# A change to a kernel

A Trainium2 kernel in Tile. Each change is traced through the code before it is run; then its result is given, and at the end why.

## The inputs

From the reference program:

~~~python
kernel_name = 'mk_prb_d2_jaxref_r8_587b2d'
~~~

The reference program's inputs, by name, type and shape:

~~~text
L0_attn_query: float32 [4, 1024, 128]
L0_attn_key: float32 [4, 256, 128]
L0_attn_value: float32 [4, 256, 128]
L0_attn_in_proj_weight: float32 [384, 128]
L0_attn_out_proj_weight: float32 [128, 128]
L0_ffn_w_gate: float32 [352, 128]
L0_ffn_w_up: float32 [352, 128]
L0_ffn_w_down: float32 [128, 352]
L1_attn_Wq: float32 [128, 128]
L1_attn_Wk: float32 [128, 128]
L1_attn_Wv: float32 [128, 128]
L1_attn_Wo: float32 [128, 128]
L1_attn_bo: float32 [128]
L1_attn_Wconv: float32 [128, 128, 3]
L1_ffn_gate_w: float32 [128, 8]
L1_ffn_bias: float32 [8]
L1_ffn_up_w: float32 [8, 128, 512]
L1_ffn_up_b: float32 [8, 512]
L1_ffn_down_w: float32 [8, 512, 128]
L1_ffn_down_b: float32 [8, 128]
L1_ffn_sw_up: float32 [128, 512]
L1_ffn_sb_up: float32 [512]
L1_ffn_sw_down: float32 [512, 128]
L1_ffn_sb_down: float32 [128]
~~~

## The kernel

This version passes the check below. Parts that the changes do not touch are left out, as marked.

~~~python
from contextlib import ExitStack
import concourse.bass as bass
import concourse.tile as tile
from concourse import mybir
from concourse._compat import with_exitstack
from concourse.masks import make_identity
F32 = mybir.dt.float32
I32 = mybir.dt.int32
BF = mybir.dt.bfloat16
AF = mybir.ActivationFunctionType
ALU = mybir.AluOpType
AX = mybir.AxisListType
PSUM = bass.MemoryType.PSUM
P = 128
NEG = -1e30
EPS = 1e-5
class Stream:
    def __init__(self, gen, total):
        self.gen, self.total, self.done, self.live = gen, total, 0.0, True
    def step(self):
        try:
            self.done += next(self.gen) or 0.0
        except StopIteration:
            self.live = False
def weave(*streams):
    streams = [s for s in streams if s is not None]
    while True:
        live = [s for s in streams if s.live]
        if not live:
            return
        min(live, key=lambda s: s.done / s.total).step()
@with_exitstack
def block_kernel(ctx: ExitStack, tc: tile.TileContext, a: dict, out: bass.AP):
    nc = tc.nc
    x_in = a["L0_attn_query"]
    B, T, E = x_in.shape
    H = 16
    D = E // H
    G = 4
    NT = T // P
# ... lines 41 to 58 stand in the diff
    count = [0]
    def mk(pool, shape, dtype, tag):
        count[0] += 1
        return pool.tile(shape, dtype, tag=tag, name=f"{tag}_{count[0]}")
    def const(shape, dtype, tag):
        return mk(cp, shape, dtype, tag)
    def big():
        return mk(p_big, [P, 2, 512], F32, "big")
    def misc():
        return mk(p_misc, [P, 512], F32, "misc")
    ident = const([P, P], F32, "ident")
    make_identity(nc, ident)
    identb = const([P, P], BF, "identb")
    nc.vector.tensor_copy(identb, ident)
    def mask(tag, width, base, step, cm):
        m = const([P, width], BF, tag)
        nc.gpsimd.memset(m, 0.0)
        nc.gpsimd.affine_select(
            out=m, in_=m, pattern=[[step, width]], compare_op=ALU.is_ge,
            fill=NEG, base=base, channel_multiplier=cm,
        )
        return m
    m0_q = mask("m0_q", P, 0, -1, 1)
    m1_q = [mask(f"m1_q{r}", 48, r, -3, 1) for r in range(3)]
    eps_c = const([P, NT, 1], F32, "eps_c")
# ... lines 84 to 91 stand in the diff
    VW = D + 1
    vaugs = []
    for layer, nkt in ((0, NT), (1, -(-TK1 // P))):
        pair = []
        for i in range(2):
            v = const([P, nkt, H * VW + 32], F32, f"vaug{layer}{i}")
            nc.vector.memset(v, 0.0)
            nc.vector.memset(
                v[:, :, : H * VW].rearrange("p j (h r) -> p j h r", r=VW)[:, :, :, D : D + 1], 1.0
            )
            pair.append(v)
        vaugs.append(pair)
    NSQ, NSK = 4, 3
    sqs, sks = [], []
    for i in range(NSQ):
        t_ = const([P, G, 512], BF, f"sq{i}")
        nc.vector.memset(t_, 0.0)
        sqs.append(t_)
    for i in range(NSK):
        t_ = const([P, G, T], BF, f"sk{i}")
        nc.vector.memset(t_, 0.0)
        nc.vector.memset(t_[96:99], 1.0)
        sks.append(t_)
    def load_x(b):
        x = const([P, NT, E], F32, f"x{b}")
        nc.sync.dma_start(out=x, in_=x_in[b].rearrange("(t p) e -> p t e", p=P))
        return x
    xs = [load_x(b) for b in range(B)]
    nat_in = mk(ring, [P, 3, E], F32, "ring")
    nc.sync.dma_start(out=nat_in, in_=a["L0_attn_in_proj_weight"].rearrange("(s p) e -> p s e", p=P))
    nat_wg = mk(ring, [P, 3, E], F32, "ring")
    nat_wu = mk(ring, [P, 3, E], F32, "ring")
    for nat, src in ((nat_wg, a["L0_ffn_w_gate"]), (nat_wu, a["L0_ffn_w_up"])):
        nc.sync.dma_start(out=nat[:, 0:2, :], in_=src[0:256, :].rearrange("(s p) e -> p s e", p=P))
# ... lines 126 to 153 stand in the diff
        return ps[:cols, :rows]
    def plain_w(tag, src):
        w = const([P, E], F32, tag)
        nc.vector.tensor_copy(w, transposed(src, P, P))
        return w
    def quant(dst, src, npart, nb):
        sc = mk(w2, [P, nb], F32, "qsc")[:npart]
        rs = mk(w2, [P, nb], F32, "qrs")[:npart]
        m = mk(w1, [P, nb, 16], F32, "qm")[:npart]
        mi = m.bitcast(I32)
        nc.vector.tensor_reduce(sc, src, axis=AX.X, op=ALU.max, apply_absolute_value=True)
        nc.vector.tensor_scalar(sc, sc, 1.0 / 6.0, 1e-12, ALU.mult, ALU.max)
        nc.vector.reciprocal(rs, sc)
        nc.vector.tensor_scalar(rs, rs, 1.0 - 2.0**-22, None, ALU.mult)
        nc.vector.tensor_tensor(dst, src, rs.unsqueeze(2).to_broadcast([npart, nb, 16]), ALU.mult)
        nc.vector.tensor_scalar(
            mi, dst.bitcast(I32), 0x7F800000, 0x00400000, ALU.bitwise_and, ALU.bitwise_or
        )
        nc.vector.tensor_scalar(m, m, 1.5, None, ALU.max)
        nc.vector.scalar_tensor_tensor(dst, dst, 2.0**-22, m, ALU.mult, ALU.add)
        nc.vector.tensor_tensor(dst, dst, m, ALU.subtract)
        nc.vector.scalar_tensor_tensor(
            dst, dst, 2.0**22, sc.unsqueeze(2).to_broadcast([npart, nb, 16]), ALU.mult, ALU.mult
        )
    def blocks(ap):
        return ap.rearrange("p (n k) -> p n k", k=16)
# ... lines 180 to 182 left out
    wgu = [const([P, INTER], F32, "wg"), const([P, INTER], F32, "wu")]
    for w, nat in zip(wgu, (nat_wg, nat_wu)):
        r = INTER - 256
        full = blocks(nat[:, 0:2, :].rearrange("p s e -> p (s e)"))
        quant(full, full, P, 16)
        quant(blocks(nat[:r, 2, :]), blocks(nat[:r, 2, :]), r, 8)
        for s, (i0, n) in enumerate(ICH):
            nc.scalar.copy(w[:, i0 : i0 + n], transposed(nat[:n, s, :], n, P))
    wd = const([P, len(ICH), E], F32, "wd")
    quant(blocks(nat_wd), blocks(nat_wd), P, INTER // 16)
    for s, (i0, n) in enumerate(ICH):
        nc.scalar.copy(wd[:n, s, :], transposed(nat_wd[:, i0 : i0 + n], P, n))
    def load_nat(name):
        nat = mk(ring, [P, E], F32, "ring")
# ... lines 197 to 201 left out
    wv1 = plain_w("wv1", load_nat("L1_attn_Wv"))
    wo1 = plain_w("wo1", load_nat("L1_attn_Wo"))
    nat_conv = mk(ring, [P, E, 3], F32, "ring")
    nc.sync.dma_start(out=nat_conv, in_=a["L1_attn_Wconv"])
# ... lines 206 to 222 stand in the diff
            nc.vector.bn_aggr(mv[:, t, :], st[:, t, :])
        nc.gpsimd.tensor_tensor(rstd, mv[:, :, 1:2], eps_c, ALU.add)
        nc.gpsimd.tensor_tensor(rstd, rstd, mhalf, ALU.pow)
        for t in range(NT):
            nc.vector.tensor_scalar(
                xn[:, t, :], x[:, t, :], mv[:, t, 0:1], rstd[:, t, :], ALU.subtract, ALU.mult
            )
        return xn
    def transpose_tokens(dst, src):
        for q in range(NT // 4):
            ps = misc()
            for t in range(4):
# ... lines 235 to 248 stand in the diff
            self.tk = TK1 if layer else T
            self.vis = Causal1() if layer else Causal0()
            self.vaug = vaugs[layer][b % 2]
            self.sk = {}
            self.ons = None
        def project(self, wq, wk, wv, srcq, srck):
# ... lines 255 to 279 stand in the diff
                for s_, (j, kp) in enumerate(kts):
                    nc.tensor.matmul(
                        ps[:kp, s_ * P : (s_ + 1) * P], srck[:, j * P : j * P + kp], wv,
                        start=True, stop=True,
                    )
                for kp in (P, kts[-1][1]) if kts[-1][1] < P else (P,):
                    some = [(s_, j) for s_, (j, n) in enumerate(kts) if n == kp]
                    s0, j1, n = some[0][0], some[0][1], len(some)
                    nc.vector.tensor_copy(
                        self.vaug[:kp, j1 : j1 + n, : H * VW].rearrange(
                            "p j (h r) -> p j h r", r=VW
                        )[:, :, :, 0:D],
                        ps[:kp, s0 * P : (s0 + n) * P].rearrange("p (j h d) -> p j h d", h=H, d=D),
                    )
                yield 1
    class Causal0:
        def by_query(self, i):
            return (i + 1) * P, i * P, m0_q
        def by_key(self, c):
            for j in range(4 * c + 4):
                q0 = max(c * 512, j * P)
                yield j, P, q0, P if j >= 4 * c else 0, 0, -1
    class Causal1:
# ... lines 303 to 315 left out
    class Unit:
        def __init__(self, ph, g, c):
            self.ph, self.g, self.c = ph, g, c
        def load(self):
            ph, g, c = self.ph, self.g, self.c
# ... lines 321 to 344 left out
        def maxima(self):
            sq, sk, c = self.sq, self.sk, self.c
            neg = mk(w2, [P, G, 4], F32, "neg")
            for t in range(4):
                kc, k0, m = self.ph.vis.by_query(4 * c + t)
                nh = 4 if kc <= 256 else 2 if kc <= 512 else 1
                for h0 in range(0, G, nh):
# ... lines 352 to 358 left out
                    for hh in range(nh):
                        h = h0 + hh
                        lhs = sq[:96, h, t * P : (t + 1) * P]
                        for n0 in range(0, kc, 512):
                            n1 = min(n0 + 512, kc)
# ... lines 364 to 370 left out
                    nc.vector.tensor_reduce(
                        neg[:, h0 : h0 + nh, t : t + 1], pv_[:, :, :kc],
                        axis=AX.X, op=ALU.max, negate=True,
# ... lines 374 to 377 left out
            flat = neg.rearrange("p h t -> p (h t)")
# ... lines 379 to 391 left out
        def weighted(self):
            ph, g, c, sq, sk = self.ph, self.g, self.c, self.sq, self.sk
            pv = mk(p_pv, [P, 512], F32, "pv")
            keys = list(ph.vis.by_key(c))
            def front(key):
                j, kp, q0, w, base, cm = key
# ... lines 398 to 400 left out
                for h0 in range(0, G, nh):
# ... lines 402 to 405 left out
                    for hh in range(nh):
                        nc.tensor.matmul(
                            ps[:kp, hh, :n], sk[:, h0 + hh, j * P : j * P + kp],
                            sq[:, h0 + hh, q0 - c * 512 : 512], start=True, stop=True,
                        )
                    nc.scalar.activation(pr[:kp, :, :n], ps[:kp, :, :n], AF.Exp, scale=SCALE)
                    if w:
                        nc.gpsimd.affine_select(
                            out=pr[:kp, :, :w], in_=pr[:kp, :, :w], pattern=[[0, nh], [1, w]],
                            compare_op=ALU.is_ge, fill=0.0, base=base, channel_multiplier=cm,
                        )
                    out_ += [pr[:, hh, :] for hh in range(nh)]
                    yield nh * n
                queue.append((key, out_))
            def back(key, prs):
                j, kp, q0, w, base, cm = key
                n = (c + 1) * 512 - q0
                for h in range(G):
                    h9 = (g * G + h) * VW
                    nc.tensor.matmul(
                        pv[32 * h : 32 * h + 32, q0 - c * 512 : 512],
                        ph.vaug[:kp, j, h9 : h9 + 32], prs[h][:kp, :n],
# ... lines 428 to 430 left out
            for key in keys:
                yield from front(key)
                if len(queue) > 1:
                    back(*queue.pop(0))
            while queue:
                back(*queue.pop(0))
# ... lines 437 to 443 stand in the diff
                    ps[:, t * P : (t + 1) * P], osb[:, t * P : (t + 1) * P], ident
                )
            v = ps.rearrange("p (t h r) -> p t h r", r=32, h=G)
            rs = mk(w2, [P, 4, G, 1], F32, "rsum")
            nc.vector.reciprocal(rs, v[:, :, :, D : D + 1])
            nc.vector.tensor_tensor(
                ph.ons[:, 4 * c : 4 * c + 4, 4 * g : 4 * g + 4, :],
                v[:, :, :, 0:D], rs.to_broadcast([P, 4, G, D]), ALU.mult,
            )
            yield 0
            if g == G - 1:
                self.finish()
        def finish(self):
            ph, c = self.ph, self.c
            wo = wo1 if ph.layer else wo0
            x = xs[ph.b]
            ps = misc()
            for t in range(4):
                nc.tensor.transpose(
                    ps[:, t * P : (t + 1) * P],
                    ph.ons[:, 4 * c + t, :, :].rearrange("p h d -> p (h d)"), ident,
                )
            oT = mk(w2, [P, 512], F32, "osb")
            nc.scalar.copy(oT, ps)
            ps = misc()
            for t in range(4):
                nc.tensor.matmul(
                    ps[:, t * P : (t + 1) * P], oT[:, t * P : (t + 1) * P], wo, start=True, stop=True
                )
# ... lines 473 to 506 stand in the diff
            yield 1
            for t in (tp, tp + 1):
                ps = misc()
                hq = mk(w2, [P, len(ICH), P], F32, "hq")
                for s, (i0, n) in enumerate(ICH):
                    nc.tensor.transpose(ps[:n, s * P : (s + 1) * P], hh[:, t % 2, i0 : i0 + n], ident)
                full = INTER // P
                nc.scalar.copy(hq[:, :full, :], ps[:, : full * P].rearrange("p (s q) -> p s q", q=P))
                n = ICH[-1][1]
                nc.scalar.copy(hq[:n, full, :], ps[:n, full * P : (full + 1) * P])
                ps = misc()
                for s, (i0, n) in enumerate(ICH):
                    nc.tensor.matmul(
                        ps[:, :E], hq[:n, s, :], wd[:n, s, :], start=s == 0, stop=s == len(ICH) - 1
# ... lines 521 to 536 stand in the diff
        x3 = xnT[:, : 3 * n].rearrange("p (n r) -> p n r", r=3)
        for r in range(3):
            nc.tensor.matmul(ps[:, :n], wconv[:, r, :], x3[:, :, r], start=r == 0, stop=r == 2)
        nc.vector.tensor_copy(kt[:, 0:1], xnT[:, 0:1])
# ... lines 541 to 645 stand in the diff
    order = [ph0[0], ph0[1], ph1[0], ph0[2], ph1[1], ph0[3], ph1[2], ph1[3]]
    units = [Unit(ph, g, c) for ph in order for g in range(G) for c in range(NC)]
    N, LEAD, U = len(units), 2, G * NC
    where = {id(ph): i * U for i, ph in enumerate(order)}
# ... lines 650 to 673 stand in the diff
            best = None
            for s in main:
                if s.live and (best is None or s.done / s.total < best[0]):
                    best = (s.done / s.total, s)
            for n0, n1, s in side:
                if s.live:
                    f = s.done / s.total * (n1 - n0 + 1) - (n - n0)
                    if (f < 1.0 or n >= n1) and (best is None or f < best[0]):
                        best = (f, s)
# ... lines 683 to 692 stand in the diff
    import concourse.bacc as _bacc
    import concourse.tile as _tile
    from concourse import mybir as _mybir
    from concourse.bass_utils import run_bass_kernel_spmd as _run
    nc = _bacc.Bacc("TRN2", target_bir_lowering=False, num_devices=1)
    arrays, args = {}, {}
# ... lines 699 to 709 stand in the diff
        block_kernel(tc, args, out)
    r = _run(nc, [arrays], core_ids=[0])
    return r.results[0]["out_0_dram"]
~~~

## The check

Each version is built for the chip and then run in the instruction-level simulator with its race detector on. The run must end, and the outputs must be finite and agree with the reference within bounds. A version can fail by a data race, a semaphore race, a deadlock, NaN or inf, wrong values, a read of memory that it has not written, or a refusal by the build. The simulator fills memory that was never written with NaN and refuses most reads of bytes that still belong to an earlier tile. Tile gives a tile its slot at its first write; tiles of one tag take their slots in the order in which the code first writes them, while other ready work may be reordered; a deadlock over slots is found when the kernel is built.

## Change 1, to the kernel above

~~~diff
--- before.py
+++ after.py
@@ -41,18 +41,26 @@
     NC = T // 512
     INTER = a["L0_ffn_w_gate"].shape[0]
     TK1 = (T - 3) // 3 + 2
-    NE = a["L1_ffn_up_w"].shape[0]
-    IE = a["L1_ffn_up_w"].shape[2]
+    NE = a["L1_ffn_gate_w"].shape[1]
+    IE = a["L1_ffn_sw_up"].shape[1]
     NI = IE // P
     ICH = [(i, min(P, INTER - i)) for i in range(0, INTER, P)]
     SCALE = float(D) ** -0.5
+    WROW = a["wall"].shape[1]
+    GROUPS = [(0, 1), (2, 3)]
+    ntiles = lambda nb: (2 * T * nb + NE * (P - 1)) // P
+    MAXT = max(ntiles(len(g_)) for g_ in GROUPS)
     cp = ctx.enter_context(tc.tile_pool(name="const", bufs=1))
     w1 = ctx.enter_context(tc.tile_pool(name="w1", bufs=1))
     w2 = ctx.enter_context(tc.tile_pool(name="w2", bufs=2))
     ring = ctx.enter_context(tc.tile_pool(name="ring", bufs=4))
-    wst = ctx.enter_context(tc.tile_pool(name="wst", bufs=B))
-    dram = ctx.enter_context(tc.tile_pool(name="dram", bufs=2, space=bass.MemoryType.DRAM))
-    dramw = ctx.enter_context(tc.tile_pool(name="dramw", bufs=B, space=bass.MemoryType.DRAM))
+    xk = ctx.enter_context(tc.tile_pool(name="xk", bufs=2))
+    spl = ctx.enter_context(tc.tile_pool(name="spl", bufs=6))
+    gp = ctx.enter_context(tc.tile_pool(name="gp", bufs=1))
+    wring = ctx.enter_context(tc.tile_pool(name="wring", bufs=5))
+    hring = ctx.enter_context(tc.tile_pool(name="hring", bufs=4))
+    dram = ctx.enter_context(tc.tile_pool(name="dram", bufs=3, space=bass.MemoryType.DRAM))
+    dram1 = ctx.enter_context(tc.tile_pool(name="dram1", bufs=1, space=bass.MemoryType.DRAM))
     p_big = ctx.enter_context(tc.tile_pool(name="p_big", bufs=3, space=PSUM))
     p_misc = ctx.enter_context(tc.tile_pool(name="p_misc", bufs=1, space=PSUM))
     p_pv = ctx.enter_context(tc.tile_pool(name="p_pv", bufs=1, space=PSUM))
@@ -84,8 +92,19 @@
     nc.gpsimd.memset(eps_c, EPS)
     mhalf = const([P, NT, 1], F32, "mhalf")
     nc.gpsimd.memset(mhalf, -0.5)
-    ones_row = const([1, P], F32, "ones_row")
-    nc.gpsimd.memset(ones_row, 1.0)
+    ones_b = const([P, P], BF, "ones_b")
+    nc.vector.memset(ones_b, 1.0)
+    below = const([P, P], BF, "below")
+    nc.gpsimd.affine_select(
+        out=below, in_=ones_b, pattern=[[1, P]], compare_op=ALU.is_gt,
+        fill=0.0, base=0, channel_multiplier=-1,
+    )
+    zrow = const([P, 1, P], F32, "zrow")
+    nc.vector.memset(zrow, 0.0)
+    iota_p = const([P, 1], F32, "iota_p")
+    nc.gpsimd.iota(iota_p, [[0, 1]], base=0, channel_multiplier=1, allow_small_or_imprecise_dtypes=True)
+    iota_j = const([P, MAXT], F32, "iota_j")
+    nc.gpsimd.iota(iota_j, [[1, MAXT]], base=0, channel_multiplier=0, allow_small_or_imprecise_dtypes=True)
     rev = const([P, NT, NE], F32, "rev")
     for e in range(NE):
         nc.gpsimd.memset(rev[:, :, e : e + 1], float(NE - e))
@@ -126,28 +145,18 @@
         nc.sync.dma_start(out=nat[: INTER - 256, 2, :], in_=src[256:INTER, :])
     nat_wd = mk(ring, [P, INTER], F32, "ring")
     nc.sync.dma_start(out=nat_wd, in_=a["L0_ffn_w_down"])
-    upw = const([P, NE + 1, IE], F32, "upw")
-    downw = const([P, NE + 1, NI, E], F32, "downw")
-    nc.gpsimd.dma_start(out=upw[:, NE, :], in_=a["L1_ffn_sw_up"])
-    nc.gpsimd.dma_start(out=downw[:, NE, :, :], in_=a["L1_ffn_sw_down"].rearrange("(c p) h -> p c h", p=P))
-    for e in range(0, NE, 4):
-        nc.gpsimd.dma_start(
-            out=upw[:, e : e + 4, :], in_=a["L1_ffn_up_w"][e : e + 4].rearrange("e h i -> h e i")
-        )
-    for e in range(0, NE, 4):
-        nc.gpsimd.dma_start(
-            out=downw[:, e : e + 4, :, :].rearrange("p e c h -> p (e c) h"),
-            in_=a["L1_ffn_down_w"][e : e + 4].rearrange("e (c p) h -> p (e c) h", p=P),
-        )
+    s_up = const([P, IE], F32, "s_up")
+    s_down = const([P, NI, E], F32, "s_down")
+    nc.gpsimd.dma_start(out=s_up, in_=a["L1_ffn_sw_up"])
+    nc.gpsimd.dma_start(out=s_down, in_=a["L1_ffn_sw_down"].rearrange("(c p) h -> p c h", p=P))
     gate_w = const([P, NE], F32, "gate_w")
     nc.sync.dma_start(out=gate_w, in_=a["L1_ffn_gate_w"])
-    gate_b = const([1, NE], F32, "gate_b")
-    nc.sync.dma_start(out=gate_b, in_=a["L1_ffn_bias"].unsqueeze(0))
+    gate_b = const([NE, 1], F32, "gate_b")
+    nc.sync.dma_start(out=gate_b, in_=a["L1_ffn_bias"].unsqueeze(1))
     bo_bc = const([P, E], F32, "bo_bc")
     nc.sync.dma_start(out=bo_bc, in_=a["L1_attn_bo"].unsqueeze(0).to_broadcast([P, E]))
-    db9 = const([NE + 1, E], F32, "db9")
-    nc.sync.dma_start(out=db9[0:NE, :], in_=a["L1_ffn_down_b"])
-    nc.sync.dma_start(out=db9[NE : NE + 1, :], in_=a["L1_ffn_sb_down"].unsqueeze(0))
+    sb_bc = const([P, E], F32, "sb_bc")
+    nc.sync.dma_start(out=sb_bc, in_=a["L1_ffn_sb_down"].unsqueeze(0).to_broadcast([P, E]))
     def transposed(src, rows, cols):
         ps = misc()
         nc.tensor.transpose(ps[:cols, :rows], src, ident[:rows, :rows])
@@ -206,17 +215,15 @@
     wconv = const([P, 3, E], F32, "wconv")
     for r in range(3):
         nc.vector.tensor_copy(wconv[:, r, :], transposed(nat_conv[:, :, r], P, P))
-    NB = (NE + 1) * NI
-    nat_ub = mk(ring, [NB, P], F32, "ring")
-    nc.sync.dma_start(out=nat_ub[0 : NE * NI, :], in_=a["L1_ffn_up_b"].rearrange("e (c p) -> (e c) p", p=P))
-    nc.sync.dma_start(out=nat_ub[NE * NI : NB, :], in_=a["L1_ffn_sb_up"].rearrange("(c p) -> c p", p=P))
-    upb = const([P, NB], F32, "upb")
-    nc.vector.tensor_copy(upb, transposed(nat_ub, NB, P))
-    def layernorm(x):
+    nat_ub = mk(ring, [NI, P], F32, "ring")
+    nc.sync.dma_start(out=nat_ub, in_=a["L1_ffn_sb_up"].rearrange("(c p) -> c p", p=P))
+    s_ub = const([P, NI], F32, "s_ub")
+    nc.vector.tensor_copy(s_ub, transposed(nat_ub, NI, P))
+    def layernorm(x, pool, tag):
         st = mk(w1, [P, NT, 6], F32, "lnst")
         mv = mk(w1, [P, NT, 2], F32, "lnmv")
         rstd = mk(w1, [P, NT, 1], F32, "lnrs")
-        xn = mk(w2, [P, NT, E], F32, "xn")
+        xn = mk(pool, [P, NT, E], F32, tag)
         for t in range(NT):
             nc.vector.bn_stats(st[:, t, :], x[:, t, :])
         for t in range(NT):
@@ -235,14 +242,15 @@
                 nc.tensor.transpose(ps[:, t * P : (t + 1) * P], src[:, 4 * q + t, :], ident)
             nc.scalar.copy(dst[:, q * 512 : (q + 1) * 512], ps)
             yield 1
-    def split3(ps, n, tag):
-        s = mk(w1, [P, 3, T], BF, tag)
-        r = mk(w1, [P, T], F32, "resid")
-        nc.scalar.copy(s[:, 0, :n], ps)
-        nc.vector.tensor_tensor(r[:, :n], ps, s[:, 0, :n], ALU.subtract)
-        nc.scalar.copy(s[:, 1, :n], r[:, :n])
-        nc.vector.tensor_tensor(s[:, 2, :n], r[:, :n], s[:, 1, :n], ALU.subtract)
-        return s
+    def split3(ps, n, dst, parts):
+        r = mk(w1, [P, 512], F32, "resid")[:, :n]
+        sp = [mk(spl, [P, 512], BF, "spl")[:, :n] for _ in range(3)]
+        nc.scalar.copy(sp[0], ps)
+        nc.vector.tensor_tensor(r, ps, sp[0], ALU.subtract)
+        nc.scalar.copy(sp[1], r)
+        nc.vector.tensor_tensor(sp[2], r, sp[1], ALU.subtract)
+        for i in range(parts):
+            nc.sync.dma_start(out=dst(i), in_=sp[i % 3])
     class Phase:
         def __init__(self, layer, b):
             self.layer, self.b = layer, b
@@ -255,25 +263,15 @@
             tk = self.tk
             self.drq = mk(dram, [H, 3, D, T], BF, "drq")
             self.drk = mk(dram, [H, 5, D, T], BF, "drk")
-            ps = big()
-            for c in range(NC):
-                nc.tensor.matmul(
-                    ps[:, c, :], wq, srcq[:, c * 512 : (c + 1) * 512], start=True, stop=True
-                )
-            s = split3(ps.rearrange("p c n -> p (c n)"), T, "qsplit")
-            for i in range(3):
-                nc.sync.dma_start(out=self.drq[:, i], in_=s[:, i, :])
-            yield 1
-            ps = big()
-            for c0 in range(0, tk, 512):
-                n = min(512, tk - c0)
-                nc.tensor.matmul(
-                    ps[:, c0 // 512, :n], wk, srck[:, c0 : c0 + n], start=True, stop=True
-                )
-            s = split3(ps.rearrange("p c n -> p (c n)")[:, :tk], tk, "ksplit")
-            for i in range(5):
-                nc.sync.dma_start(out=self.drk[:, i, :, :tk], in_=s[:, i % 3, :tk])
-            yield 1
+            for w, src, n_all, dr, parts in (
+                (wq, srcq, T, self.drq, 3), (wk, srck, tk, self.drk, 5)
+            ):
+                for c0 in range(0, n_all, 512):
+                    n = min(512, n_all - c0)
+                    ps = misc()
+                    nc.tensor.matmul(ps[:, :n], w, src[:, c0 : c0 + n], start=True, stop=True)
+                    split3(ps[:, :n], n, lambda i: dr[:, i, :, c0 : c0 + n], parts)
+                    yield 1
             for j0 in range(0, tk, 512):
                 ps = misc()
                 kts = [(j, min(P, tk - j * P)) for j in range(j0 // P, min(j0 // P + 4, -(-tk // P)))]
@@ -437,7 +435,7 @@
             osb = mk(w2, [P, 512], F32, "osb")
             nc.scalar.copy(osb, pv)
             if ph.ons is None:
-                ph.ons = mk(w2, [P, NT, H, D], F32, "on")
+                ph.ons = mk(w1, [P, NT, H, D], F32, "on")
             ps = misc()
             for t in range(4):
                 nc.tensor.transpose(
@@ -473,34 +471,33 @@
             xc = x[:, 4 * c : 4 * c + 4, :].rearrange("p t e -> p (t e)")
             nc.vector.tensor_tensor(xc, xc, ps, ALU.add)
     def before0(ph, state):
-        xn = layernorm(xs[ph.b])
+        xn = layernorm(xs[ph.b], w2, "xn")
         state["xn"] = xn
         yield 1
-        xnT = mk(w2, [P, T], F32, "xnT")
+        xnT = mk(w1, [P, T], F32, "xnT")
         yield from transpose_tokens(xnT, xn)
         yield from ph.project(wq0, wk0, wv0, xnT, xnT)
     def ffn0(b, state):
         x, xn = xs[b], state["xn"]
-        xq = mk(w1, [P, NT, E], F32, "xq")
         flat = blocks(xn.rearrange("p t e -> p (t e)"))
-        quant(blocks(xq.rearrange("p t e -> p (t e)")), flat, P, T // 16)
+        for i in range(2):
+            half = flat[:, i * T // 32 : (i + 1) * T // 32, :]
+            quant(half, half, P, T // 32)
         yield 1
-        xqT = mk(w2, [P, T], F32, "xnT")
-        yield from transpose_tokens(xqT, xq)
+        xqT = mk(w1, [P, T], F32, "xqT")
+        yield from transpose_tokens(xqT, xn)
         for tp in range(0, NT, 2):
-            hh = mk(w2, [P, 2, INTER], F32, "hh")
+            hh = mk(w1, [P, 2, INTER], F32, "hh")
             for t in (tp, tp + 1):
                 ps = big()
                 for s in range(2):
                     nc.tensor.matmul(
                         ps[:, s, :INTER], xqT[:, t * P : (t + 1) * P], wgu[s], start=True, stop=True
                     )
-                sg = mk(w2, [P, INTER], F32, "sg")
-                nc.scalar.activation(sg, ps[:, 0, :INTER], AF.Tanh, scale=0.5)
-                nc.vector.scalar_tensor_tensor(sg, sg, 1.0, ps[:, 0, :INTER], ALU.add, ALU.mult)
-                nc.vector.scalar_tensor_tensor(
-                    hh[:, t % 2, :], sg, 0.5, ps[:, 1, :INTER], ALU.mult, ALU.mult
-                )
+                h = hh[:, t % 2, :]
+                nc.scalar.activation(h, ps[:, 0, :INTER], AF.Tanh, scale=0.5)
+                nc.vector.scalar_tensor_tensor(h, h, 1.0, ps[:, 0, :INTER], ALU.add, ALU.mult)
+                nc.vector.scalar_tensor_tensor(h, h, 0.5, ps[:, 1, :INTER], ALU.mult, ALU.mult)
                 yield 1
             hb = blocks(hh.rearrange("p t i -> p (t i)"))
             quant(hb, hb, P, 2 * INTER // 16)
@@ -521,16 +518,15 @@
                     )
                 nc.vector.tensor_tensor(x[:, t, :], x[:, t, :], ps[:, :E], ALU.add)
                 yield 1
-    def before1(ph, state):
+    def before1(ph, state, grp):
         x = xs[ph.b]
-        xn = layernorm(x)
+        xn = layernorm(x, xk, "xn2")
+        state["xn2"] = xn
         nc.gpsimd.tensor_tensor(x, x, bo_bc.unsqueeze(1).to_broadcast([P, NT, E]), ALU.add)
         yield 1
-        xnT = mk(w2, [P, T], F32, "xnT")
+        xnT = mk(w1, [P, T], F32, "xn2T")
         yield from transpose_tokens(xnT, xn)
         state["xn2T"] = xnT
-        state["xd"] = mk(dramw, [P, T], F32, "xd")
-        nc.sync.dma_start(out=state["xd"], in_=xnT)
         kt = mk(w1, [P, TK1], F32, "ktmp")
         ps = misc()
         n = TK1 - 1
@@ -541,105 +537,237 @@
         nc.vector.tensor_copy(kt[:, 1:TK1], ps[:, :n])
         yield 1
         yield from ph.project(wq1, wk1, wv1, xnT, kt)
-        yield from routing(state)
-    def routing(state):
+        yield from grp.route(ph.b, xnT)
+    class Group:
+        def __init__(self, batches):
+            self.batches = batches
+            self.nt = nt = NT * len(batches)
+            self.tiles = ntiles(len(batches))
+            self.o = mk(gp, [P, 2, nt, NE], F32, "g_o")
+            self.w = mk(gp, [P, 2, nt, 1], F32, "g_w")
+            self.m = mk(gp, [P, nt + 1, NE], BF, "g_m")
+            nc.gpsimd.memset(self.m[:, nt, :], 0.0)
+            self.xs = mk(dram1, [self.tiles * P, E], F32, f"xs{batches[0]}")
+            self.ys = mk(dram1, [self.tiles * P, E], F32, f"ys{batches[0]}")
+            nc.gpsimd.dma_start(
+                out=self.xs.rearrange("(t p) e -> p t e", p=P),
+                in_=zrow.to_broadcast([P, self.tiles, E]),
+            )
+        def route(self, b, xnT):
+            t0 = NT * self.batches.index(b)
+            ps = misc()
+            for c in range(NC):
+                pg = big()[:NE, 0, :]
+                nc.tensor.matmul(
+                    pg, gate_w, xnT[:, c * 512 : (c + 1) * 512], start=True, stop=True
+                )
+                sT = mk(w1, [P, 512], F32, "resid")[:NE]
+                nc.scalar.activation(sT, pg, AF.Sigmoid, bias=gate_b)
+                for t in range(4):
+                    nc.tensor.transpose(
+                        ps[:, (4 * c + t) * NE : (4 * c + t + 1) * NE],
+                        sT[:, t * P : (t + 1) * P], ident[:NE, :NE],
+                    )
+            shape = [P, NT, NE]
+            s = mk(w1, shape, F32, "rt_s")
+            nc.vector.tensor_copy(s, ps[:, : NT * NE].rearrange("p (t e) -> p t e", e=NE))
+            yield 1
+            m1, m2 = (self.w[:, k, t0 : t0 + NT, :] for k in range(2))
+            o1, o2 = (self.o[:, k, t0 : t0 + NT, :] for k in range(2))
+            top = mk(w1, [P, NT, 1], F32, "rt_top")
+            s2 = mk(w1, shape, F32, "rt_s2")
+            def first_largest(dst, m, v):
+                nc.vector.tensor_reduce(m, v, axis=AX.X, op=ALU.max)
+                nc.vector.tensor_tensor(dst, v, m.to_broadcast(shape), ALU.is_equal)
+                nc.vector.tensor_tensor(dst, dst, rev, ALU.mult)
+                nc.vector.tensor_reduce(top, dst, axis=AX.X, op=ALU.max)
+                nc.vector.tensor_tensor(dst, dst, top.to_broadcast(shape), ALU.is_equal)
+            first_largest(o1, m1, s)
+            nc.vector.scalar_tensor_tensor(s2, o1, -4.0, s, ALU.mult, ALU.add)
+            first_largest(o2, m2, s2)
+            nc.vector.tensor_tensor(self.m[:, t0 : t0 + NT, :], o1, o2, ALU.add)
+            nc.vector.scalar_tensor_tensor(top, m1, 1e-6, m2, ALU.add, ALU.add)
+            nc.vector.reciprocal(top, top)
+            nc.vector.tensor_tensor(m1, m1, top, ALU.mult)
+            nc.vector.tensor_tensor(m2, m2, top, ALU.mult)
+            yield 1
+        def plan(self):
+            nt, nj = self.nt, self.tiles
+            ps = misc()[:, : (nt + 1) * NE].rearrange("p (t e) -> p t e", e=NE)
+            nc.tensor.matmul(ps, below, self.m, start=True, stop=False)
+            for t in range(nt):
+                nc.tensor.matmul(
+                    ps[:, t + 1 :, :], ones_b,
+                    self.m[:, t : t + 1, :].to_broadcast([P, nt - t, NE]),
+                    start=False, stop=t == nt - 1,
+                )
+            yield 1
+            ni = mk(w1, [P, NE], I32, "pl_ni")
+            nf = mk(w1, [P, NE], F32, "pl_nf")
+            en = mk(w1, [P, 1, NE], F32, "pl_en")
+            nc.vector.tensor_scalar(ni, ps[:, nt, :], float(P - 1), None, ALU.add)
+            nc.vector.tensor_scalar(ni, ni, 7, None, ALU.arith_shift_right)
+            nc.vector.tensor_copy(nf, ni)
+            nc.vector.tensor_copy(en[:, :, 0], nf[:, 0:1])
+            for e in range(1, NE):
+                nc.vector.tensor_tensor(en[:, :, e], en[:, :, e - 1], nf[:, e : e + 1], ALU.add)
+            st = mk(w1, [P, 1, NE], F32, "pl_st")
+            nc.vector.tensor_tensor(st[:, 0, :], en[:, 0, :], nf, ALU.subtract)
+            slot = mk(w1, [P, nt, NE], F32, "pl_slot")
+            nc.vector.scalar_tensor_tensor(
+                slot, st.to_broadcast([P, nt, NE]), float(P), ps[:, :nt, :], ALU.mult, ALU.add
+            )
+            self.rows = mk(gp, [P, 2, nt], I32, "g_rows")
+            row = mk(w1, [P, nt, 1], F32, "pl_row")
+            for k in range(2):
+                nc.vector.tensor_tensor(self.o[:, k], self.o[:, k], slot, ALU.mult)
+                nc.vector.tensor_reduce(row, self.o[:, k], axis=AX.X, op=ALU.add)
+                nc.vector.tensor_copy(self.rows[:, k, :], row[:, :, 0])
+            cmp = mk(w1, [P, MAXT, NE], F32, "ktmp")[:, :nj]
+            ex = mk(w1, [P, MAXT, 1], F32, "pl_ex")[:, :nj]
+            nc.vector.tensor_tensor(
+                cmp, iota_j[:, :nj].unsqueeze(2).to_broadcast([P, nj, NE]),
+                en.to_broadcast([P, nj, NE]), ALU.is_ge,
+            )
+            nc.vector.tensor_reduce(ex, cmp, axis=AX.X, op=ALU.add)
+            nc.vector.tensor_scalar(ex, ex, float(NE - 1), float(P), ALU.min, ALU.mult)
+            self.wrows = mk(gp, [P, MAXT], I32, "g_wrows")
+            nc.vector.tensor_scalar(self.wrows[:, :nj], ex[:, :, 0], iota_p, None, ALU.add)
+            yield 1
+        def scatter(self, states):
+            for bi, b in enumerate(self.batches):
+                xn = states[b]["xn2"]
+                for t in range(NT):
+                    for k in range(2):
+                        i = nc.gpsimd.indirect_dma_start(
+                            out=self.xs,
+                            out_offset=bass.IndirectOffsetOnAxis(
+                                ap=self.rows[:, k, bi * NT + t : bi * NT + t + 1], axis=0
+                            ),
+                            in_=xn[:, t, :], in_offset=None,
+                        )
+                        tc.declare_no_dep(i.ins, group=f"sc{self.batches[0]}", reason="no two tokens share a row")
+                        tc.add_to_no_dep_group(f"sc{self.batches[0]}", i.ins)
+                    if t % 4 == 3:
+                        yield 1
+        def experts(self):
+            for j0 in range(0, self.tiles, 4):
+                nj = min(4, self.tiles - j0)
+                xg = mk(w2, [P, 4, E], F32, "xg")
+                nc.sync.dma_start(
+                    out=xg[:, :nj, :],
+                    in_=self.xs[j0 * P : (j0 + nj) * P].rearrange("(t p) e -> p t e", p=P),
+                )
+                ws = []
+                for j in range(j0, j0 + nj):
+                    w = mk(wring, [P, WROW], F32, "wexp")
+                    nc.gpsimd.indirect_dma_start(
+                        out=w, out_offset=None, in_=a["wall"],
+                        in_offset=bass.IndirectOffsetOnAxis(ap=self.wrows[:, j : j + 1], axis=0),
+                    )
+                    ws.append(w)
+                ps = misc()
+                for t in range(nj):
+                    nc.tensor.transpose(ps[:, t * P : (t + 1) * P], xg[:, t, :], ident)
+                xT = mk(w2, [P, 4, P], F32, "xgT")
+                nc.vector.tensor_copy(
+                    xT[:, :nj, :], ps[:, : nj * P].rearrange("p (t n) -> p t n", n=P)
+                )
+                yield 1
+                hs = []
+                for t0 in range(0, nj, 2):
+                    pu = big()
+                    for t in range(t0, min(t0 + 2, nj)):
+                        for c in range(NI):
+                            nc.tensor.matmul(
+                                pu[:, t - t0, c * P : (c + 1) * P],
+                                ws[t][:, c * P : (c + 1) * P], xT[:, t, :], start=True, stop=True,
+                            )
+                        h = mk(hring, [P, NI, P], F32, "hact")
+                        for c in range(NI):
+                            nc.scalar.activation(
+                                h[:, c, :], pu[:, t - t0, c * P : (c + 1) * P], AF.Gelu,
+                                bias=ws[t][:, 2 * IE + c : 2 * IE + c + 1],
+                            )
+                        hs.append(h)
+                ps = misc()
+                y = mk(w2, [P, 4, E], F32, "xg")
+                for t in range(nj):
+                    for c in range(NI):
+                        nc.tensor.matmul(
+                            ps[:, t * P : (t + 1) * P], hs[t][:, c, :],
+                            ws[t][:, IE + c * P : IE + (c + 1) * P],
+                            start=c == 0, stop=c == NI - 1,
+                        )
+                    nc.vector.tensor_tensor(
+                        y[:, t, :], ps[:, t * P : (t + 1) * P], ws[t][:, 2 * IE + NI :], ALU.add
+                    )
+                nc.sync.dma_start(
+                    out=self.ys[j0 * P : (j0 + nj) * P].rearrange("(t p) e -> p t e", p=P),
+                    in_=y[:, :nj, :],
+                )
+                yield 1
+        def combine(self, b, state):
+            x = xs[b]
+            acc = mk(w1, [P, NT, E], F32, "acc")
+            nc.sync.dma_start(out=acc, in_=state["acc"])
+            bi = self.batches.index(b)
+            for t in range(NT):
+                for k in range(2):
+                    yk = mk(w2, [P, E], F32, "yk")
+                    i = bi * NT + t
+                    nc.gpsimd.indirect_dma_start(
+                        out=yk, out_offset=None, in_=self.ys,
+                        in_offset=bass.IndirectOffsetOnAxis(ap=self.rows[:, k, i : i + 1], axis=0),
+                    )
+                    nc.vector.scalar_tensor_tensor(
+                        acc[:, t, :], yk, self.w[:, k, i, :], acc[:, t, :], ALU.mult, ALU.add
+                    )
+                if t % 2 == 1:
+                    yield 1
+            mx = mk(w1, [P, NT, 1], F32, "mx")
+            nc.vector.tensor_reduce(mx, acc, axis=AX.X, op=ALU.max, apply_absolute_value=True)
+            nc.vector.tensor_scalar(mx, mx, 0.1, 1e-6, ALU.mult, ALU.add)
+            nc.vector.reciprocal(mx, mx)
+            nc.vector.tensor_scalar(mx, mx, 0.1, None, ALU.mult)
+            for t in range(NT):
+                nc.vector.scalar_tensor_tensor(
+                    acc[:, t, :], acc[:, t, :], mx[:, t, :], x[:, t, :], ALU.mult, ALU.add
+                )
+            nc.sync.dma_start(out=out[b].rearrange("(t p) e -> p t e", p=P), in_=acc)
+            yield 1
+    def shared(state):
         xnT = state["xn2T"]
-        ps = misc()
-        for t in range(NT):
-            dst = ps[:, t * NE : (t + 1) * NE]
-            nc.tensor.matmul(dst, xnT[:, t * P : (t + 1) * P], gate_w, start=True, stop=False)
-            nc.tensor.matmul(dst, ones_row, gate_b, start=False, stop=True)
-        shape = [P, NT, NE]
-        s = mk(w1, shape, F32, "rt_s")
-        nc.scalar.activation(s, ps[:, : NT * NE].rearrange("p (t e) -> p t e", e=NE), AF.Sigmoid)
-        m1 = mk(w1, [P, NT, 1], F32, "rt_m1")
-        m2 = mk(w1, [P, NT, 1], F32, "rt_m2")
-        top = mk(w1, [P, NT, 1], F32, "rt_top")
-        o1 = mk(w1, shape, F32, "rt_o1")
-        o2 = mk(w1, shape, F32, "rt_o2")
-        s2 = mk(w1, shape, F32, "rt_s2")
-        def first_largest(dst, m, v):
-            nc.vector.tensor_reduce(m, v, axis=AX.X, op=ALU.max)
-            nc.vector.tensor_tensor(dst, v, m.to_broadcast(shape), ALU.is_equal)
-            nc.vector.tensor_tensor(dst, dst, rev, ALU.mult)
-            nc.vector.tensor_reduce(top, dst, axis=AX.X, op=ALU.max)
-            nc.vector.tensor_tensor(dst, dst, top.to_broadcast(shape), ALU.is_equal)
-        first_largest(o1, m1, s)
-        nc.vector.scalar_tensor_tensor(s2, o1, -4.0, s, ALU.mult, ALU.add)
-        first_largest(o2, m2, s2)
-        nc.vector.tensor_tensor(o1, o1, o2, ALU.add)
-        nc.vector.tensor_tensor(o1, o1, s, ALU.mult)
-        nc.vector.scalar_tensor_tensor(m1, m1, 1e-6, m2, ALU.add, ALU.add)
-        nc.vector.reciprocal(m1, m1)
-        w9 = mk(wst, [P, NT, NE + 1], F32, "w9")
-        nc.gpsimd.memset(w9[:, :, NE : NE + 1], 1.0)
-        nc.vector.tensor_tensor(w9[:, :, 0:NE], o1, m1.to_broadcast(shape), ALU.mult)
-        ps = big()
-        for t in range(NT):
-            nc.tensor.transpose(
-                ps[: NE + 1, t // 4, (t % 4) * P : (t % 4 + 1) * P], w9[:, t, :], ident
+        state["acc"] = mk(dram, [P, NT, E], F32, "acc")
+        for c2 in range(NC):
+            hs = []
+            for i0 in range(0, NI, 2):
+                ps = big()
+                for i in range(2):
+                    nc.tensor.matmul(
+                        ps[:, i, :], s_up[:, (i0 + i) * P : (i0 + i + 1) * P],
+                        xnT[:, c2 * 512 : (c2 + 1) * 512], start=True, stop=True,
+                    )
+                for i in range(2):
+                    h = mk(hring, [P, NI, P], F32, "hact").rearrange("p c n -> p (c n)")
+                    nc.scalar.activation(
+                        h, ps[:, i, :], AF.Gelu, bias=s_ub[:, i0 + i : i0 + i + 1]
+                    )
+                    hs.append(h)
+            ps = misc()
+            for t in range(4):
+                for i in range(NI):
+                    nc.tensor.matmul(
+                        ps[:, t * P : (t + 1) * P], hs[i][:, t * P : (t + 1) * P],
+                        s_down[:, i, :], start=i == 0, stop=i == NI - 1,
+                    )
+            acc = mk(w2, [P, 4, E], F32, "xg")
+            nc.vector.tensor_tensor(
+                acc, ps.rearrange("p (t e) -> p t e", e=E),
+                sb_bc.unsqueeze(1).to_broadcast([P, 4, E]), ALU.add,
             )
-        w9T = mk(w1, [P, T], F32, "resid")[: NE + 1]
-        nc.vector.tensor_copy(w9T, ps[: NE + 1].rearrange("p c n -> p (c n)"))
-        drw = mk(dramw, [NE + 1, T], F32, "drw")
-        nc.sync.dma_start(out=drw, in_=w9T)
-        state["w9"], state["w9T"] = w9, drw
-        yield 1
-    def experts(b, state):
-        x, w9 = xs[b], state["w9"]
-        xnT = mk(w2, [P, T], F32, "xnT")
-        nc.sync.dma_start(out=xnT, in_=state["xd"])
-        w9T = mk(w1, [P, T], F32, "resid")[: NE + 1]
-        nc.sync.dma_start(out=w9T, in_=state["w9T"])
-        acc = mk(w2, [P, NT, E], F32, "xn")
-        for e in [NE, *range(NE)]:
-            hs = []
-            for ic in range(NI):
-                ps = big()
-                for c in range(NC):
-                    nc.tensor.matmul(
-                        ps[:, c, :], upw[:, e, ic * P : (ic + 1) * P],
-                        xnT[:, c * 512 : (c + 1) * 512], start=True, stop=True,
-                    )
-                h = mk(ring, [P, T], F32, "ring")
-                col = e * NI + ic
-                nc.scalar.activation(
-                    h, ps.rearrange("p c n -> p (c n)"), AF.Gelu, bias=upb[:, col : col + 1]
-                )
-                hs.append(h)
-                yield 1
-            ps = big()
-            po = ps.rearrange("p c (t e) -> p (c t) e", e=E)
-            for t in range(NT):
-                for ic in range(NI):
-                    nc.tensor.matmul(
-                        po[:, t, :], hs[ic][:, t * P : (t + 1) * P], downw[:, e, ic, :],
-                        start=ic == 0, stop=ic == NI - 1 and e < NE,
-                    )
-                if e == NE:
-                    nc.tensor.matmul(
-                        po[:, t, :], w9T[:, t * P : (t + 1) * P], db9, start=False, stop=True
-                    )
-                if t % 4 == 3:
-                    yield 1
-            if e == NE:
-                nc.vector.tensor_copy(acc, po)
-            else:
-                for t in range(NT):
-                    nc.vector.scalar_tensor_tensor(
-                        acc[:, t, :], po[:, t, :], w9[:, t, e : e + 1], acc[:, t, :], ALU.mult, ALU.add
-                    )
+            nc.sync.dma_start(out=state["acc"][:, 4 * c2 : 4 * c2 + 4, :], in_=acc)
             yield 1
-        mx = mk(w1, [P, NT, 1], F32, "mx")
-        nc.vector.tensor_reduce(mx, acc, axis=AX.X, op=ALU.max, apply_absolute_value=True)
-        nc.vector.tensor_scalar(mx, mx, 0.1, 1e-6, ALU.mult, ALU.add)
-        nc.vector.reciprocal(mx, mx)
-        nc.vector.tensor_scalar(mx, mx, 0.1, None, ALU.mult)
-        for t in range(NT):
-            nc.vector.scalar_tensor_tensor(
-                acc[:, t, :], acc[:, t, :], mx[:, t, :], x[:, t, :], ALU.mult, ALU.add
-            )
-        nc.sync.dma_start(out=out[b].rearrange("(t p) e -> p t e", p=P), in_=acc)
     st0, st1 = [{} for _ in range(B)], [{} for _ in range(B)]
     ph0 = [Phase(0, b) for b in range(B)]
     ph1 = [Phase(1, b) for b in range(B)]
@@ -650,24 +778,51 @@
     fillers = []
     def filler(n0, n1, gen, total):
         fillers.append((n0, n1, Stream(gen, float(total))))
+    groups = []
     for b in range(1, B):
         w = where[id(ph0[b])]
-        filler(max(0, w - 7), w - 2, before0(ph0[b], st0[b]), 7)
+        filler(max(0, w - 7), w - 2, before0(ph0[b], st0[b]), 9)
     for b in range(B):
         w = where[id(ph0[b])]
         filler(w, w + 7, ffn0(b, st0[b]), 23)
-        w = where[id(ph1[b])]
-        filler(w - 6 if b < 3 else w - 6, w - 2, before1(ph1[b], st1[b]), 10)
+    def group_of(b):
+        for g_ in groups:
+            if b in g_.batches:
+                return g_
+        groups.append(Group(next(bs for bs in GROUPS if b in bs)))
+        return groups[-1]
+    def block1(b):
+        yield from before1(ph1[b], st1[b], group_of(b))
+        yield from shared(st1[b])
+    def plan(bs):
+        grp = group_of(bs[0])
+        yield from grp.plan()
+        yield from grp.scatter(st1)
+    def experts(bs):
+        yield from group_of(bs[0]).experts()
+    def combine(b):
+        yield from group_of(b).combine(b, st1[b])
+    for b in range(B):
+        w0 = where[id(ph0[b])] + 10
+        filler(w0, min(where[id(ph1[b])] - 2, w0 + 5), block1(b), 12)
+    filler(25, 26, plan((0, 1)), 6)
+    filler(27, 45, experts((0, 1)), 20)
+    filler(43, 46, combine(0), 5)
+    filler(46, 48, combine(1), 5)
+    filler(55, 55, plan((2, 3)), 6)
+    filler(56, 65, experts((2, 3)), 20)
+    filler(66, 66, combine(2), 5)
+    filler(67, 67, combine(3), 5)
     for _ in before0(ph0[0], st0[0]):
         pass
     units[0].load()
-    for n in range(N + LEAD):
+    for n in range(N + LEAD + 2):
         if n + 1 < N:
             units[n + 1].load()
         main = []
         if n < N:
             main.append(Stream(units[n].maxima(), units[n].max_total()))
-        if n >= LEAD:
+        if LEAD <= n < N + LEAD:
             main.append(Stream(units[n - LEAD].weighted(), units[n - LEAD].exp_total()))
         side = [f for f in fillers if f[0] <= n and f[2].live]
         while True:
@@ -683,10 +838,10 @@
             if best is None:
                 break
             best[1].step()
-    for b in range(B):
-        for _ in experts(b, st1[b]):
-            pass
+    for n0, n1, s in fillers:
+        assert not s.live and s.done == s.total, (n0, n1, s.done, s.total)
 _UNUSED = ("L0_attn_key", "L0_attn_value")
+_STACKED = ("L1_ffn_up_w", "L1_ffn_down_w", "L1_ffn_up_b", "L1_ffn_down_b")
 _OUT = ((4, 1024, 128), "float32")
 def kernel(**inputs):
     import numpy as _np
@@ -699,11 +854,28 @@
     for name, v in inputs.items():
         if name in _UNUSED:
             continue
+        if name in _STACKED:
+            continue
         v = _np.ascontiguousarray(v)
         arrays[f"in_{name}_dram"] = v
         args[name] = nc.dram_tensor(
             f"in_{name}_dram", v.shape, _mybir.dt.from_np(v.dtype), kind="ExternalInput"
         ).ap()
+    uw, dw, ub, db = (_np.asarray(inputs[n]) for n in _STACKED)
+    ne, h, i = uw.shape
+    wall = _np.concatenate(
+        [
+            uw.reshape(ne, h, 128, i // 128).transpose(0, 1, 3, 2).reshape(ne * 128, i),
+            dw.reshape(ne * 128, i // 128 * h),
+            ub.reshape(ne * 128, i // 128),
+            _np.repeat(db, 128, axis=0),
+        ],
+        axis=1,
+    )
+    arrays["in_wall_dram"] = wall
+    args["wall"] = nc.dram_tensor(
+        "in_wall_dram", wall.shape, _mybir.dt.from_np(wall.dtype), kind="ExternalInput"
+    ).ap()
     shape, dtype = _OUT
     out = nc.dram_tensor("out_0_dram", shape, _mybir.dt.from_np(_np.dtype(dtype)), kind="ExternalOutput").ap()
     with _tile.TileContext(nc) as tc:
~~~

### Trace

1. The diff in order.
 - Sizes: `NE`, `IE`, `WROW`, `GROUPS`, `ntiles`, `MAXT`; pools `xk`(2), `spl`(6), `gp`(1), `wring`(5), `hring`(4), `dram`(3), `dram1`(1).
 - Constants: `ones_b`, `below`, `zrow`, `iota_p`, `iota_j`, `s_up`, `s_down`, `gate_b` as `[NE, 1]`, `sb_bc`, `s_ub`.
 - `split3`/`project`: 512-column chunks through `misc()`, tags `resid` and `spl`.
 - `ons`, `xnT`, `hh` move to `w1`; `ffn0` quantises `xn` in place.
 - `Group`: route, plan, scatter, experts, combine, with DRAM tiles `xs`, `ys`; new `shared`.
 - Schedule: new filler windows, a longer loop, asserts on totals.
 - Host: `wall` is built.

2. Sizes. The output is (4, 1024, 128), so B=4, T=1024, E=128, NT=8, NC=2. The name `db9` with `NE + 1` rows gives NE=8. A `hact` tile `[P, NI, P]` viewed as 512 columns needs NI=4, hence IE=512. `ntiles(2)` = (4096+1016)//128 = 39.

3. Does `wall` agree with its reader? Up column c*128+p is hidden index p*4+c. The down row p holds indices p*4+c in chunk c, and `ub` row p holds the same four. The width is 512+512+4+128=1156, and `ws[t][:, 2 * IE + NI :]` is the last 128. The permutation cancels.

4. Chunked projection. `split3` calls `dst(i)` before the loop moves on, so the closure is bound correctly. The key length is TK1=342, one chunk. Three `spl` tiles are used per call out of six slots. The partition-to-`[H, D, n]` DMA shape is the same form as before.

5. Do the asserts on totals hold? `before0`: 1+2+(2+2+2)=9. `before1`: 1+2+1 plus project 2+1+1, plus route 2, plus shared 2, =12. Plan 2+4=6. Experts 10 trips of 2 =20. Combine 4+1=5. All match.

6. Plan arithmetic. `below` keeps m>k, so it gives the rank within a token tile. The first matmul has `start=True` over all 17*8=136 columns; later ones add on subsets where the bits are set, as the Trainium skill's PSUM page states for matmuls without `first_mm`. Column nt gets the full count. `(n+127)>>7` gives tiles per expert, `en` the running end, `st` the start. `ex` counts ends at or below j, capped at 7. Ranks remain exact in fp32.

7. `ps` in `plan` is read after `yield 1` while the `misc` tag has one slot. Can another stream's misc tile close a cycle? The readers need only `pl_*` tiles and earlier matmuls, none needing a later misc tile. They can run and release the slot.

8. `gp` has one slot. Group 1 is made in `block1(2)` (n from 34), and its `g_w` is first written in `route(2)` near n=39, while group 0's `g_w` is read by `combine` up to n=47. That write waits for those reads. Do those reads wait on it? Combine needs `ys`, `yk`, `acc`, `mx`. Route has already copied `ps` into `rt_s`, so misc is free, and `shared` does not use route's results. There is no cycle on the printed lines.

9. Lifetimes. `xn2` has 2 slots: batches 0,1 are scattered by n=26, batch 2 writes from 34. `xn2T` windows are 10–14, 18–23, 34–39, 50–54, disjoint. `ons`: the next phase starts after the previous `finish`. `hact` and `xg` are not held across another stream's yields while wanting a further slot. `wexp`: 4 held of 5, one experts stream at a time.

10. Scatter. The rows are distinct and the group removes scatter-to-scatter order as declared. The zero fill is outside the group. Padding rows stay zero, and expert work on them is finite.

11. Who writes `ys` before `combine` reads it? Windows: `filler(27, 45, experts((0, 1)), 20)` and `filler(43, 46, combine(0), 5)`. They overlap at 43–45. Step rule for experts: done/20*19-(n-27) < 1.
 - n=27: done 0→2 (0 and .95 are below 1, 1.9 is not).
 - n=42: 16*.95=15.2 <16 goes, 17*.95=16.15 does not. So done=17.
 - Seventeen yields are eight full trips plus the first half of the ninth. `ys` rows of tiles 0..31 are written; 32..38 are not.

12. n=43. Combine has f=0, experts f=.15, so combine steps first once main has moved. Its first step gathers tokens t=0,1 of batch 0 for both choices from `self.ys`. Tile draws no dependency from a read to a write not yet traced; the later write is instead held behind this read. Then experts (.15 against .8) goes to 18 and tiles 32..35 are written. Combine's second step, t=2,3, follows with tiles 0..35 written.

13. n=44: experts f=.1 goes to 19, combine f=.6 goes to 3. n=45: experts f=.05 steps before combine (.4), so the last trip is written. The sharpest exposure is therefore the first step: 256 tokens, two choices each.

14. Do those tokens point at tile 32 or above? The 4096 assignments over 8 experts fill 32 tiles plus padding, half a tile on average per expert. Expert 7 starts near 28+3.5=31.5 tiles if balanced. Its first ranks, held by these very tokens (about 64 of them), lie in its start tile. If the start is 32 or more, they read unwritten DRAM; if it is 31 or less, this step is mostly safe. The counts depend on the drawn data, which the printed lines do not give. Skewed counts can move the start either way. In the second and third steps, ranks up to about 200 reach the next tile, normally inside 0..35.

15. Final windows: experts((2,3)) is forced done at 65, combine 66 and 67, and the loop ends at 67. Combine 1 starts at 46. Only combine 0 overlaps its producer.

16. Weighing. The other hunks hold on the printed lines. The one fault found is that combine 0 is traced before the experts' last two trips, so a gather of `ys` can take rows never written, which the simulator fills with NaN. It depends on where the last expert starts, about even odds. The forecast is a read of unwritten memory, with a substantial chance that the drawn routing avoids it.

Verdict before the run: it reads memory that it has not written, or goes out of bounds (chance of passing: 46 in 100).

### Result

The version produced NaN or inf.

~~~text
NonfiniteError: ys0_598_2513 has 896 nan elements, 5.46875% of the runs that the gather moves
~~~

## Trying a fix

Steps 11, 12 and 14 name it: `ys0_598_2513` is group 0's `ys`; 896 NaN elements are 7 of a gather's 128 rows (5.46875%). `combine(0)` must start after n=45; `combine(1)` must then follow it, since both hold `acc` and `yk` slots.

~~~diff
--- before.py
+++ after.py
@@ -808,6 +808,6 @@
     filler(25, 26, plan((0, 1)), 6)
     filler(27, 45, experts((0, 1)), 20)
-    filler(43, 46, combine(0), 5)
-    filler(46, 48, combine(1), 5)
+    filler(46, 46, combine(0), 5)
+    filler(47, 48, combine(1), 5)
     filler(55, 55, plan((2, 3)), 6)
     filler(56, 65, experts((2, 3)), 20)
~~~

The experts of batches 0 and 1 are forced to finish at n=45, so every row of `ys` is written in program order before the first gather. Each combine runs alone, so the one `acc` slot and two `yk` slots cannot form a cycle. The last reads of `g_w` end at n=48, before `route(3)`, and the totals stay 5. A hidden race or wrong value in later gathers remains possible. Chance of passing: 84 in 100.

The patched version passed the check.

The pass confirms that with the gathers traced after the last `ys` write, the NaN is gone and the outputs agree; the patched version was not run on a chip. The patch cures the fault and gives up the planned overlap of `combine(0)` with the experts at n=43 to 45. "`combine(0)` must start after n=45" holds only while `filler(27, 45, experts((0, 1)), 20)` stays; ending that window earlier could also serve. The slot of `g_w` passes to group 1 at `route(2)`, near n=39, and not at `route(3)`; as step 8 has it, that write waits for those reads, here up to n=48.

## Why change 1 failed

Program order decides which write of a DRAM tile a gather can depend on: Tile makes it wait for writes already traced, and holds later ones behind it. In the version before the change, each `experts` call ran after the loop and summed into its own `acc` tile in SBUF, so no gather from another stream's buffer existed. On a chip, by the code, the gather would take whatever the DRAM rows held before, finite or not.

The trace in hindsight. The forecast named the fault; the check reported it as NaN in a gather, where the verdict had expected a read of unwritten memory. Steps 11 and 12 decided it and hold. Step 14 left the outcome open because the drawn data is not printed; the result settles that the routing reached unwritten rows. Step 10 relied on what `declare_no_dep` leaves ordered around the zero fill and the loads of `xs`. The patched version passed with those lines unchanged and the race detector on, which agrees with that reading but did not test it alone. Step 4's key length of 342 in one chunk is that of layer 1 only; layer 0 has 1024 keys in two chunks, as step 5 counts. No second fault showed.

To carry over. When interleaved generators share a buffer, check for each read that the write of every row it can take is traced before it; where the row numbers come from data and nothing bounds them, that means every row the producer fills. Where the step windows overlap, the progress fractions give the order of the trace.
